# A change to a kernel

A Trainium2 kernel in raw Bass for eight cores. Each change is traced through the code before it is run; then its result is given, and at the end why.

## The inputs

From the reference program:

~~~python
kernel_name = 'mk_sandwich_d1_jaxref_1024_826f98'
def setup_inputs(seed: int = 0):
    np.random.seed(seed)
    _w = jnp.asarray
    def _L0_attn_setup():
        import math
        import jax, jax.numpy as jnp
        import numpy as np
        N_HEAD = 16
        STEP_DIM = 4
        def _make_mask(T):
            m = jnp.tril(jnp.ones((T, T), dtype=jnp.float32))
            cols = jnp.arange(T)
            keep_col = cols % STEP_DIM != STEP_DIM - 1
            return m * keep_col[None, :].astype(jnp.float32)
        key = jax.random.key(seed)
        ks = jax.random.split(key, 9)
        B, T, C = (2, 2048, 1024)
        s = 1.0 / math.sqrt(C)
        return {'x': jax.random.normal(ks[0], (B, T, C), dtype=jnp.float32), 'Wq': jax.random.normal(ks[1], (C, C), dtype=jnp.float32) * s, 'bq': jnp.zeros((C,), dtype=jnp.float32), 'Wk': jax.random.normal(ks[2], (C, C), dtype=jnp.float32) * s, 'bk': jnp.zeros((C,), dtype=jnp.float32), 'Wv': jax.random.normal(ks[3], (C, C), dtype=jnp.float32) * s, 'bv': jnp.zeros((C,), dtype=jnp.float32), 'Wp': jax.random.normal(ks[4], (C, C), dtype=jnp.float32) * s, 'bp': jnp.zeros((C,), dtype=jnp.float32)}
    _L0_attn_in = _L0_attn_setup()
    def _L0_ffn_setup():
        import jax, jax.numpy as jnp
        import numpy as np
        NUM_OPS, B, T, D = (8, 8, 512, 1024)
        key = jax.random.key(seed)
        k1, k2, k3, k4 = jax.random.split(key, 4)
        x = jax.random.normal(k1, (B, T, D), dtype=jnp.float32)
        W = jax.random.normal(k2, (NUM_OPS, D, D), dtype=jnp.float32) * 0.02
        b = jnp.zeros((NUM_OPS, D), dtype=jnp.float32)
        logits = 0.001 * jax.random.normal(k3, (NUM_OPS,), dtype=jnp.float32)
        u = jax.random.uniform(k4, (NUM_OPS,), dtype=jnp.float32, minval=1e-06, maxval=1.0 - 1e-06)
        return {'x': x, 'W': W, 'b': b, 'logits': logits, 'u': u}
    _L0_ffn_in = _L0_ffn_setup()
    _d = {
        "L0_attn_x": _L0_attn_in["x"],
        "L0_attn_Wq": _L0_attn_in["Wq"],
        "L0_attn_bq": _L0_attn_in["bq"],
        "L0_attn_Wk": _L0_attn_in["Wk"],
        "L0_attn_bk": _L0_attn_in["bk"],
        "L0_attn_Wv": _L0_attn_in["Wv"],
        "L0_attn_bv": _L0_attn_in["bv"],
        "L0_attn_Wp": _L0_attn_in["Wp"],
        "L0_attn_bp": _L0_attn_in["bp"],
        "L0_ffn_W": _L0_ffn_in["W"],
        "L0_ffn_b": _L0_ffn_in["b"],
        "L0_ffn_logits": _L0_ffn_in["logits"],
        "L0_ffn_u": _L0_ffn_in["u"],
    }
    _x0 = _d["L0_attn_x"]
    _d["L0_attn_x"] = jax.random.normal(jax.random.fold_in(jax.random.key(seed), 1), (4, 4096, 1024), dtype=_x0.dtype)
    del _x0
    return _d
~~~

## The kernel

This version passes the check below. Parts that the changes do not touch are left out, as marked.

~~~python
import numpy as np
import ml_dtypes
import concourse.bass as bass
import concourse.mybir as mybir
from concourse.bass_utils import run_bass_kernel_spmd
from concourse.bass_core_rust import IndirectOffsetOnAxis
F32 = mybir.dt.float32
BF16 = mybir.dt.bfloat16
I32 = mybir.dt.int32
AF = mybir.ActivationFunctionType
ALU = mybir.AluOpType
AX = mybir.AxisListType
B, T, C, H, D = 4, 4096, 1024, 16, 64
KT = 3072
TQ = 2048
NT = 4
EPS = 1e-5
SBUF_LOW = 2176
SBUF_HIGH = 229368
LOG8 = float(np.log(8.0))
BAND = 86
N0 = [0, 84, 170, 256, 340, 426]
DIAG = [[0], [1], [2, 5], [3, 4]]
def host_masks(r):
    m = np.zeros((128, 6, BAND), dtype=np.float32)
    for j in range(6):
        key = 128 * j + np.arange(128)
        pos = 4 * (key // 3) + key % 3
        query = 2 * (N0[j] + np.arange(BAND)) + r
        m[:, j, :] = pos[:, None] <= query[None, :]
    return np.ascontiguousarray(m.reshape(128, 6 * BAND))
def steps_of(t):
    full = [[(c, 0, 512, 0)] for c in range(6 * t)]
    diag = []
    for js in DIAG:
        off, parts = 0, []
        for j in js:
            parts.append((6 * t + j, N0[j], 512 - N0[j], off))
            off += 512 - N0[j]
        diag.append(parts)
    return full + diag
STEPS = []
FIRST, LAST = [], []
# ... lines 44 to 48 left out
NP = len(STEPS) // 2
BASE = [FIRST[8 * t] for t in range(NT)]
COUNT = [LAST[8 * t + 7] + 1 - FIRST[8 * t] for t in range(NT)]
TAIL = [12, 13, 14, 15]
def masked(s):
    k, parts = STEPS[s]
    return parts[0][0] >= 6 * (k // 8)
def unit_us(u):
    return {"K": 1.32, "Q": 1.73, "V": 1.73, "N": 0.4, "C": 0.2, "O": 1.73, "F": 1.73}[u[0]]
def proj_units(n):
    q = [("Q", n, e) for e in range(8)]
    k0, k1 = [[("K", g, e) for e in range(8)] for g in (2 * n, 2 * n + 1)]
    v0, v1 = [[("V", g, sc, eh) for sc in range(3) for eh in range(2)] for g in (2 * n, 2 * n + 1)]
    k0 = k0[:3] + [("N", "Q", n, 0)] + k0[3:6] + [("N", "Q", n, 1)] + k0[6:]
    v0 = v0[:3] + [("N", "K", 2 * n, 0)] + v0[3:5] + [("N", "K", 2 * n, 1)] + v0[5:]
    v1 = v1[:2] + [("N", "K", 2 * n + 1, 0)] + v1[2:4] + [("N", "K", 2 * n + 1, 1)] + v1[4:] + [("C", n)]
    return q + k0 + v0 + k1 + v1
def lead_units():
    t = [("T", i) for i in range(10)]
    k0, k1 = [[("K", g, e) for e in range(8)] for g in (0, 1)]
    q = [("Q", 0, e) for e in range(8)]
    v = [("V", g, sc, eh) for g in (0, 1) for sc in range(3) for eh in range(2)]
    out = t[:3] + k0[:2] + t[3:4] + k0[2:4] + t[4:5] + k0[4:6] + t[5:6] + k0[6:]
    out += k1[:1] + t[6:7] + k1[1:3] + t[7:8] + k1[3:4] + [("N", "K", 0, 0)] + k1[4:5] + t[8:9] + k1[5:7] + t[9:]
    out += k1[7:] + [("N", "K", 0, 1)] + q[:4] + [("N", "K", 1, 0)] + q[4:] + [("N", "K", 1, 1)]
    out += v[:2] + [("N", "Q", 0, 0)] + v[2:5] + [("N", "Q", 0, 1)] + v[5:8] + [("C", 0)] + v[8:]
    return out
def post_units():
    o = [[("O", s, eh) for eh in range(2)] for s in range(16)]
    f = [[("F", s, eh) for eh in range(2)] for s in range(16)]
    mid = o[0] + o[1]
    for s in range(2, 12):
        mid += o[s] + f[s - 2]
    mid += f[10] + f[11]
    return mid
# ... lines 84 to 96 left out
def whole(u):
    return (u, 0, 8 if u[0] in "KQVOF" else 1)
def step_us(s):
    return sum(w for _, _, w, _ in STEPS[s][1]) / 512
def clock(fills):
    begin, end, now = [], {}, 0.0
    for m in range(NP):
        begin.append(now)
        wide = step_us(2 * m) + step_us(2 * m + 1)
        pe = 0.2 + 0.22 * wide
        for u, c0, c1 in fills.get(m, []):
            pe += unit_us(u) * (c1 - c0) / whole(u)[2]
            end[u] = now + pe
        pe += 0.1 + 0.44 * wide
        now += max(pe, 0.2 + 1.07 * wide)
    begin.append(now)
    return begin, end
def token_tiles():
    def kv(g):
        return [("kv", 384 * g + 128 * i, g % 2, 128 * i) for i in range(3)]
    def qt(n):
        return [("q", 512 * n + 128 * i, 2, 128 * i) for i in range(4)]
    out = kv(0) + kv(1) + qt(0)
    for n in range(1, 4):
        out += qt(n) + kv(2 * n) + kv(2 * n + 1)
    return out
TILES = token_tiles()
Q_TILE = [6, 10, 20, 30]
KV_TILE = [0, 3, 14, 17, 24, 27, 34, 37]
def make_order():
    ln = {i: 5.0 + 2.7 * i for i in range(10)}
    lead, end, now = lead_units(), {}, 0.0
    for u in lead:
        if u[0] == "T":
            now = max(now, ln[u[1]] + 4.3)
        now += 0.8 if u[0] == "T" else unit_us(u)
        end[u] = now
    lead_us = now + 1.0
    ln = {i: x - lead_us for i, x in ln.items()}
    end = {u: x - lead_us for u, x in end.items()}
    fills = {}
    for t in range(3):
        fills.update(spread(proj_units(t + 1), BASE[t], COUNT[t] * 0.94))
    fills.update(spread(post_units(), BASE[3] + 1, COUNT[3] * 0.98))
    begin, fill_end = clock(fills)
    end.update(fill_end)
    start = [begin[BASE[t]] for t in range(NT)] + [begin[NP]]
    ln.update({10 + i: end["Q", 0, 7] - 2.0 + 4.0 * i for i in range(4)})
    ln.update({14 + i: end["V", 1, 1, 1] + 4.0 * i for i in range(6)})
    for t in (0, 1):
        q_free, kv_free = end["Q", t + 1, 7], end["V", 2 * t + 2, 2, 1]
        ln.update({Q_TILE[t + 2] + i: max(q_free - 4.0, ln[Q_TILE[t + 2] - 1] + 4.0) + 4.2 * i for i in range(4)})
        ln.update({KV_TILE[2 * t + 4] + i: max(kv_free - 4.0, ln[KV_TILE[2 * t + 4] - 1] + 4.0) + 4.2 * i for i in range(3)})
        ln.update({KV_TILE[2 * t + 5] + i: start[t + 1] - 2.0 + 5.0 * i for i in range(3)})
    pe, dve, act, pool, sp = [], [], [], [], []
# ... lines 152 to 168 left out
        elif u[0] in "KQ":
# ... lines 170 to 208 left out
    for i in range(40):
# ... lines 210 to 213 left out
            dve.append((x + 3.3, "apply", i))
        else:
            act.append((x + 2.4, "rstd", i))
            dve.append((x + 4.3, "apply", i))
            sp.append((x + 5.3, "feature", i))
            if i + 3 < 40:
                sp.append((x + 5.4, "token", i + 3))
    sp.append((-400.0, "consts", 0))
    for i in range(10):
        sp.append((-399.0 + i, "token", i))
    sp.append((-393.5, "consts", 1))
    for i in range(3):
        sp.append((-250.0 + i, "token", 10 + i))
    dve.append((-400.0, "fixed", 0))
    act.append((-400.0, "warm", 0))
    act.append((ln[9] + 3.0, "gumbel", 0))
    dve.append((ln[9] + 12.0, "select", 0))
# ... lines 231 to 233 left out
            act.append((x, "exp", 2 * m + a))
            if masked(2 * m + a):
                pool.append((x + 1.1, "mask", 2 * m + a))
    for k in range(32):
        x = begin[LAST[k] + 2] if LAST[k] + 2 <= NP else begin[NP] + 1.0
        dve.append((x, "ycopy", k))
        by = sp if k < 31 else act
        by.append((x + 1.4, "zrow", k))
        dve.append((x + 4.2, "zinv", k))
        by.append((x + 4.6, "zout", k))
        by.append((x + 7.6, "zback", k))
        dve.append((x + 13.5, "ynorm", k))
    at = begin[NP] + 16.0
    z_at, x_at, f_at, last_at = [0.0, 1.4, 5.2, 9.0], [2.8, 6.6, 10.4, 12.8], [15.2, 18.6, 22.0, 26.0], [17.4, 21.0, 24.5, 28.3]
    for j, s in enumerate(TAIL):
        dve.append((at + z_at[j], "tailz", s))
        act.append((at + z_at[j] + 1.4, "tailzroot", s))
        dve.append((at + x_at[j], "tailx", s))
# ... lines 252 to 266 left out
PE_Q, DVE_Q, ACT_Q, POOL_Q, SP_Q = make_order()
def numbers(queue, *kinds):
    out = {}
    for _, kind, key in queue:
        if kind in kinds:
            out[key] = len(out) + 1
    return out
UNITS = [part[0] for _, kind, part in PE_Q if kind == "unit" and part[1] == 0]
UNIT_N = {u: i + 1 for i, u in enumerate(UNITS)}
EVD_N = numbers(DVE_Q, "evict")
EVA_N = numbers(ACT_Q, "evict")
SQ_N = numbers(DVE_Q, "square")
SQUARES = list(SQ_N)
NORM_N = numbers(DVE_Q, "norm")
MASK_N = numbers(POOL_Q, "mask")
ZADD_N = numbers(DVE_Q, "zadd")
FADD_N = numbers(DVE_Q, "fadd")
BROWS = 16
def build_nc():
    nc = bass.Bass("TRN2", target_bir_lowering=False, dynamic_dma_scratch_size=2048)
    xq_d = nc.dram_tensor("xq", [TQ, C], F32, kind="ExternalInput").ap()
    xkv_d = nc.dram_tensor("xkv", [KT, C], F32, kind="ExternalInput").ap()
    wq_d = nc.dram_tensor("wq", [C, C], F32, kind="ExternalInput").ap()
    wk_d = nc.dram_tensor("wk", [C, C], F32, kind="ExternalInput").ap()
    wv_d = nc.dram_tensor("wv", [C, C], F32, kind="ExternalInput").ap()
    wp_d = nc.dram_tensor("wp", [C, C], F32, kind="ExternalInput").ap()
    bq_d = nc.dram_tensor("bq", [128, 8], F32, kind="ExternalInput").ap()
    bk_d = nc.dram_tensor("bk", [128, 8], F32, kind="ExternalInput").ap()
    bv_d = nc.dram_tensor("bv", [1, C], F32, kind="ExternalInput").ap()
    bp_d = nc.dram_tensor("bp", [1, C], F32, kind="ExternalInput").ap()
    wf_d = nc.dram_tensor("wf", [8 * C, C], F32, kind="ExternalInput").ap()
    bf_d = nc.dram_tensor("bf", [8, C], F32, kind="ExternalInput").ap()
    lu_d = nc.dram_tensor("lu", [1, 16], F32, kind="ExternalInput").ap()
    mk_d = nc.dram_tensor("mk", [128, 6 * BAND], F32, kind="ExternalInput").ap()
    out_d = nc.dram_tensor("out", [TQ, C], F32, kind="ExternalOutput").ap()
    zscr_d = nc.dram_tensor("zscr", [32, C], F32, kind="Internal").ap()
# ... lines 303 to 318 left out
    def sb(name, shape, dt):
        size = int(np.prod(shape[1:])) * (2 if dt == BF16 else 4)
        place[name] = top[0]
        top[0] += (size + 31) // 32 * 32
        assert top[0] <= SBUF_HIGH
        return nc.alloc_sbuf_tensor_at(name, shape, dt, offset=place[name])
    def over(name, shape, dt, home, skip=0):
        return nc.alloc_sbuf_tensor_at(name, shape, dt, offset=place[home] + skip)
    Ksb = sb("Ksb", [128, 8, 8, 384], BF16)
    Vsb = sb("Vsb", [128, 24, C], BF16)
    QY = sb("QY", [128, NT, 8, 512], BF16)
    wkb = sb("wkb", [128, 8, C], BF16)
    wqb = sb("wqb", [128, 8, C], BF16)
    wvb = sb("wvb", [128, 8, C], BF16)
# ... lines 333 to 338 left out
    bvb = sb("bvb", [128, C], F32)
# ... lines 340 to 356 left out
    cc = sb("cc", [128, 8], F32)
# ... lines 358 to 373 left out
    zf = over("zf", [128, C], F32, "wvb", 8192)
    ff = over("ff", [128, C], F32, "wvb", 12288)
# ... lines 376 to 384 left out
    sps = [nc.alloc_psum_tensor(f"sps{i}", [128, 2, 512], F32) for i in range(2)]
    yzs = nc.alloc_psum_tensor("yz", [128, 2, 512], F32)
    yps, zps = yzs[:, 0, :], yzs[:, 1, :]
    pjs = nc.alloc_psum_tensor("pj", [128, 2, 512], F32)
    pj = [pjs[:, i, :] for i in range(2)]
    tail_ps = [pjs[:], sps[0][:], sps[1][:], yzs[:]]
    def sem(name):
        return nc.alloc_semaphore(name=name)
    s_lead = [sem(f"s_lead{i}") for i in range(10)]
    s_tok = [sem(f"s_tok{i}") for i in range(3)]
    s_turnin = sem("s_turnin")
    s_feat = sem("s_feat")
    s_cbf = sem("s_cbf")
    s_const = sem("s_const")
    s_lu = sem("s_lu")
    s_bv = sem("s_bv")
    s_w = {(n, h): sem(f"s_{n}{h}") for n in ("wk", "wq", "wv", "wp") for h in range(2)}
# ... lines 402 to 477 left out
    def evicted(u):
        if u[0] in "KQV":
            return (s_eva, EVA_N[u]) if u in EVA_N else (s_evd, EVD_N[u])
        if u[0] == "N":
            return s_norm, NORM_N[u]
        if u[0] == "C":
            return s_cmax, u[1] + 1
        return (s_zadd, ZADD_N[u[1:]]) if u[0] == "O" else (s_fadd, FADD_N[u[1:]])
    def fm_view(i):
        _, _, slot, col = TILES[i]
        return fm[slot][:, :, col:col + 128]
    def x_of(i):
        return xs_lead[i] if i < 10 else xs_in[i % 3]
    def turn_bank(i):
        return sps[i % 2][:, (i // 2) % 2, :].bitcast(BF16).rearrange("p (c f) -> p c f", c=8)
    def tensor_engine():
        PE = nc.tensor
        def wait_tiles(first, count):
            if first < 10:
                PE.wait_ge(s_feat, first + count)
            else:
                for i in (first + count - 2, first + count - 1):
                    PE.wait_ge(s_fm[i % 2], 16 * (i // 2 - 4))
        def turnin(i):
            PE.wait_ge(s_apply, i + 1)
            if i >= 4:
                PE.wait_ge(s_feat, i - 3)
            for c in range(8):
                mm = PE.transpose(turn_bank(i)[:, c, :], tok[i % 2][:, 128 * c:128 * c + 128], cbf[:, 160:288])
            mm.then_inc(s_turnin, 1)
        def unit(part):
            u, c0, c1 = part
            n = UNIT_N[u]
            ps = pj[n % 2]
            if n > 2 and c0 == 0:
                free_sem, free_n = evicted(UNITS[n - 3])
                PE.wait_ge(free_sem, free_n)
            if u[0] == "K":
                _, g, e = u
                if e == 0 and c0 == 0:
                    wait_tiles(KV_TILE[g], 3)
                if g == 0 and e % 4 == 0:
                    PE.wait_ge(s_w["wk", e // 4], 16)
                for c in range(c0, c1):
                    mm = PE.matmul(ps[:, 0:384], wkb[:, c, 128 * e:128 * e + 128], fm[g % 2][:, c, :],
                                   start=(c == 0), stop=(c == 7))
            elif u[0] == "Q":
                _, t, e = u
                if e == 0 and c0 == 0:
                    wait_tiles(Q_TILE[t], 4)
                for c in range(c0, c1):
                    if t == 0 and e == 0 and c % 4 == 0:
                        PE.wait_ge(s_w["wq", c // 4], 16)
                    mm = PE.matmul(ps[:], wqb[:, c, 128 * e:128 * e + 128], fmQ[:, c, :],
                                   start=(c == 0), stop=(c == 7))
            elif u[0] == "V":
                _, g, sc, eh = u
                for c in range(c0, c1):
                    if (g, sc, eh) == (0, 0, 0) and c % 4 == 0:
                        PE.wait_ge(s_w["wv", c // 4], 16)
                    mm = PE.matmul(ps[:], fm[g % 2][:, c, 128 * sc:128 * sc + 128],
                                   wvb[:, c, 512 * eh:512 * eh + 512], start=(c == 0), stop=(c == 7))
# ... lines 540 to 584 left out
        def qk_ready(t):
            for u in (("K", 2 * t, 7), ("K", 2 * t + 1, 7), ("Q", t, 7)):
                ev_sem, ev_n = evicted(u)
                PE.wait_ge(ev_sem, ev_n)
        def pv(m):
            k, _ = STEPS[2 * m]
            t, hp = k // 8, k % 8
            if m == FIRST[k]:
                if hp == 0:
                    PE.wait_ge(s_evd, EVD_N["V", 2 * t + 1, 2, 1])
                if k > 0:
                    PE.wait_ge(s_ycopy, k)
            for s in (2 * m, 2 * m + 1):
                if masked(s):
                    PE.wait_ge(s_mask, MASK_N[s])
                else:
                    PE.wait_ge(s_exp, s + 1)
# ... lines 602 to 628 left out
        def tail_begin(s, eh):
            bank = tail_ps[s - 12][:, eh, :]
            PE.matmul(bank, bsel[:], brow[0][:, 512 * eh:512 * eh + 512], start=True, stop=False)
            for c in range(7):
                PE.matmul(bank, QY[:, 3, c, 128 * (s - 12):128 * (s - 11)],
                          wpb[:, c, 512 * eh:512 * eh + 512], start=False, stop=False)
        def tail_end(s, eh):
            PE.matmul(tail_ps[s - 12][:, eh, :], QY[:, 3, 7, 128 * (s - 12):128 * (s - 11)],
                      wpb[:, 7, 512 * eh:512 * eh + 512], start=False, stop=True).then_inc(s_ot, 1)
# ... lines 638 to 662 left out
        def tail_f(s):
            PE.wait_ge(s_turn[s % 2], 16 * (s // 2 + 1))
            for eh in range(2):
                bank = tail_ps[s - 12][:, eh, :]
                PE.matmul(bank, bsel[:], brow[1][:, 512 * eh:512 * eh + 512], start=True, stop=False)
                for c in range(8):
                    mm = PE.matmul(bank, ln3T[s % 2][:, c, :], wfb[:, c, 512 * eh:512 * eh + 512],
                                   start=False, stop=(c == 7))
                mm.then_inc(s_ft, 1)
        PE.wait_ge(s_cbf, 16)
        for _, kind, key in PE_Q:
# ... lines 674 to 686 left out
    def vector_engine():
        V = nc.vector
        def stats(i):
            x, st = x_of(i), lnst[:, i % 2, :]
            if i < 10:
                V.wait_ge(s_lead[i], 16)
            else:
                V.wait_ge(s_tok[i % 3], 16 * ((i - 10) // 3 + 1))
            V.bn_stats(out=st[:, 0:6], in_=x[:, 0:512]).then_inc(s_bn, 1)
            V.bn_stats(out=st[:, 6:12], in_=x[:, 512:1024]).then_inc(s_bn, 1)
            V.wait_ge(s_bn, 2 * i + 2)
            V.bn_aggr(out=st[:, 12:14], in_=st[:, 0:12]).then_inc(s_stat, 1)
        def apply(i):
            st = lnst[:, i % 2, :]
            V.wait_ge(s_rstd, i + 1)
            if i >= 12:
                V.wait_ge(s_fm[i % 2], 16 * (i // 2 - 5))
            elif i >= 2:
                V.wait_ge(s_turnin, i - 1)
            V.tensor_scalar(out=tok[i % 2][:], in0=x_of(i)[:], scalar1=st[:, 12:13], scalar2=st[:, 15:16],
                            op0=ALU.subtract, op1=ALU.mult).then_inc(s_apply, 1)
        def evict(u):
            ps = pj[UNIT_N[u] % 2]
            V.wait_ge(s_unit, UNIT_N[u])
            if u[0] == "V":
                _, g, sc, eh = u
                if u == ("V", 0, 0, 0):
                    V.wait_ge(s_bv, 16)
                V.tensor_tensor(out=Vsb[:, 3 * g + sc, 512 * eh:512 * eh + 512], in0=ps[:],
                                in1=bvb[:, 512 * eh:512 * eh + 512], op=ALU.add).then_inc(s_evd, 1)
            elif u[0] == "K":
                _, g, e = u
                V.tensor_scalar(out=Ksb[:, g, e, :], in0=ps[:, 0:384], scalar1=bkc[:, e:e + 1], scalar2=None,
                                op0=ALU.add).then_inc(s_evd, 1)
            else:
                _, t, e = u
                V.tensor_scalar(out=QY[:, t, e, :], in0=ps[:], scalar1=bqc[:, e:e + 1], scalar2=None,
                                op0=ALU.add).then_inc(s_evd, 1)
        def square(u):
            _, what, n, half = u
            ev_sem, ev_n = evicted((what, n, 4 * half + 3))
            V.wait_ge(ev_sem, ev_n)
            if SQ_N[u] > 1:
                V.wait_ge(s_unit, UNIT_N[SQUARES[SQ_N[u] - 2]])
            if what == "K":
                src = Ksb[:, n, 4 * half:4 * half + 4, :].rearrange("p e f -> p (e f)")
                V.tensor_tensor(out=ksq[:, 0:1536], in0=src, in1=src, op=ALU.mult).then_inc(s_sq, 1)
            else:
                src = QY[:, n, 4 * half:4 * half + 4, :].rearrange("p e f -> p (e f)")
                V.tensor_tensor(out=ksq[:], in0=src, in1=src, op=ALU.mult).then_inc(s_sq, 1)
        def norm(u):
            _, what, n, half = u
            ps = pj[UNIT_N[u] % 2]
            V.wait_ge(s_unit, UNIT_N[u])
            if what == "K":
                V.reduce_max(out=nkm[:, half, n:n + 1], in_=ps[:, 0:384], axis=AX.X).then_inc(s_norm, 1)
            else:
                V.reduce_max(out=nqm[:, half:half + 1], in_=ps[:], axis=AX.X).then_inc(s_norm, 1)
        def bound(n):
            V.wait_ge(s_norm, max(NORM_N["N", "K", 2 * n + 1, 1], NORM_N["N", "Q", n, 1]))
            V.reduce_max(out=dgt[:, 0:2], in_=nkm[:, :, 0:2 * n + 2], axis=AX.X).then_inc(s_bnd, 1)
            V.wait_ge(s_bnd, 4 * n + 1)
            V.tensor_tensor(out=dgt[:, 2:4], in0=dgt[:, 0:2], in1=nqm[:], op=ALU.mult).then_inc(s_bnd, 1)
            V.wait_ge(s_bnd, 4 * n + 2)
            for h in range(2):
                V.tensor_scalar(out=prodm[:, 4 * h:4 * h + 4], in0=cfs[:, 16 + 4 * h:20 + 4 * h],
                                scalar1=dgt[:, 2 + h:3 + h], scalar2=None, op0=ALU.mult).then_inc(s_bnd, 1)
        def cmax(n):
            V.wait_ge(s_unit, UNIT_N["C", n])
            V.tensor_scalar(out=cc[:], in0=pj[UNIT_N["C", n] % 2][:, 0:8], scalar1=1e-12, scalar2=None,
                            op0=ALU.max).then_inc(s_cmax, 1)
        def negate(n):
            V.wait_ge(s_croot, n + 1)
            V.tensor_scalar(out=negc[:, 8 * n:8 * n + 8], in0=cc[:], scalar1=0.5, scalar2=-1.0,
                            op0=ALU.add, op1=ALU.mult).then_inc(s_negc, 1)
        def select():
# ... lines 763 to 781 left out
        def ycopy(k):
            V.wait_ge(s_pv, LAST[k] + 1)
            if k >= 2:
                V.wait_ge(s_ynorm, k - 1)
            V.tensor_copy(out=yev[:, k % 2, :], in_=yps[:]).then_inc(s_ycopy, 1)
            V.tensor_copy(out=zev[:, k % 2, :], in_=zps[:]).then_inc(s_zcopy, 1)
        def zinv(k):
            V.wait_ge(s_zrow[k % 2], 32 * (k // 2 + 1))
            V.tensor_tensor(out=zi[:, k % 2, 0, :], in0=zr[:, k % 2, 0, :], in1=zr[:, k % 2, 1, :],
                            op=ALU.add).then_inc(s_zsum, 1)
            V.wait_ge(s_zsum, k + 1)
            V.reciprocal(out=zi[:, k % 2, 1, :], in_=zi[:, k % 2, 0, :]).then_inc(s_zinv, 1)
        def ynorm(k):
            t, hp = k // 8, k % 8
            V.wait_ge(s_zback[k % 2], 32 * (k // 2 + 1))
            V.tensor_tensor(out=QY[:, t, hp, :], in0=yev[:, k % 2, :], in1=zb[:, k % 2, :],
                            op=ALU.mult).then_inc(s_ynorm, 1)
        def zadd(key):
            s, eh = key
            u = ("O", s, eh)
            if u == ("O", 0, 0):
                V.wait_ge(s_bp, 16)
            V.wait_ge(s_unit, UNIT_N[u])
            if s > 0:
                V.wait_ge(s_x1, 2 * s - 1)
                V.wait_ge(s_zbn, 2 * s - 1 + eh)
            V.tensor_tensor(out=zf[:, 512 * eh:512 * eh + 512], in0=pj[UNIT_N[u] % 2][:],
                            in1=bpb[:, 512 * eh:512 * eh + 512], op=ALU.add).then_inc(s_zadd, 1)
        def zstat(s):
            st = zst[:, s % 2, :]
            for eh in range(2):
                V.wait_ge(s_zadd, ZADD_N[s, eh])
                V.bn_stats(out=st[:, 6 * eh:6 * eh + 6], in_=zf[:, 512 * eh:512 * eh + 512]).then_inc(s_zbn, 1)
            V.wait_ge(s_zbn, 2 * s + 2)
            V.bn_aggr(out=st[:, 12:14], in_=st[:, 0:12]).then_inc(s_zstat, 1)
        def x1(s):
            st, xt = zst[:, s % 2, :], xst[:, s % 2, :]
            V.wait_ge(s_zroot, s + 1)
            V.wait_ge(s_res[s % 4], 16 * (s // 4 + 1))
            V.scalar_tensor_tensor(out=xr[s % 4][:], in0=zf[:], scalar=st[:, 15:16], in1=xr[s % 4][:],
                                   op0=ALU.mult, op1=ALU.add).then_inc(s_x1, 1)
            V.tensor_tensor(out=sml[:, s % 4, 0:1], in0=st[:, 12:13], in1=st[:, 15:16], op=ALU.mult).then_inc(s_x1, 1)
            V.wait_ge(s_x1, 2 * s + 1)
            for eh in range(2):
                V.bn_stats(out=xt[:, 6 * eh:6 * eh + 6], in_=xr[s % 4][:, 512 * eh:512 * eh + 512]).then_inc(s_xbn, 1)
            V.wait_ge(s_xbn, 2 * s + 2)
            V.bn_aggr(out=xt[:, 12:14], in_=xt[:, 0:12]).then_inc(s_xstat, 1)
        def layer3(s):
            xt = xst[:, s % 2, :]
            V.wait_ge(s_xroot, s + 1)
            if s > 0:
                V.wait_ge(s_turn[(s - 1) % 2], 16 * ((s - 1) // 2 + 1))
            V.tensor_scalar(out=ln3[:], in0=xr[s % 4][:], scalar1=xt[:, 12:13], scalar2=xt[:, 15:16],
                            op0=ALU.subtract, op1=ALU.mult).then_inc(s_ln3, 1)
        def fadd(key):
            s, eh = key
            u = ("F", s, eh)
            if u == ("F", 0, 0):
                V.wait_ge(s_bf, 16)
            V.wait_ge(s_unit, UNIT_N[u])
            if s > 0:
                V.wait_ge(s_fin, 2 * s - 1)
            V.tensor_tensor(out=ff[:, 512 * eh:512 * eh + 512], in0=pj[UNIT_N[u] % 2][:],
                            in1=bfb[:, 512 * eh:512 * eh + 512], op=ALU.add).then_inc(s_fadd, 1)
        def fstat(s):
            st = fst[:, s % 2, :]
            for eh in range(2):
                V.wait_ge(s_fadd, FADD_N[s, eh])
                V.bn_stats(out=st[:, 6 * eh:6 * eh + 6], in_=ff[:, 512 * eh:512 * eh + 512]).then_inc(s_fbn, 1)
            V.wait_ge(s_fbn, 2 * s + 2)
            V.bn_aggr(out=st[:, 12:14], in_=st[:, 0:12]).then_inc(s_fstat, 1)
        def final(s):
            st, x = fst[:, s % 2, :], xr[s % 4]
            V.wait_ge(s_froot, s + 1)
            V.scalar_tensor_tensor(out=x[:], in0=ff[:], scalar=st[:, 15:16], in1=x[:],
                                   op0=ALU.mult, op1=ALU.add).then_inc(s_fin, 1)
            V.scalar_tensor_tensor(out=sml[:, s % 4, 1:2], in0=st[:, 12:13], scalar=st[:, 15:16],
                                   in1=sml[:, s % 4, 0:1], op0=ALU.mult, op1=ALU.add).then_inc(s_fin, 1)
            V.wait_ge(s_fin, 2 * s + 2)
            V.tensor_scalar(out=x[:], in0=x[:], scalar1=sml[:, s % 4, 1:2], scalar2=None,
                            op0=ALU.subtract).then_inc(s_done, 1)
        def tail_z(s):
            j = s - 12
            for eh in range(2):
                V.wait_ge(s_ot, 2 * j + eh + 1)
                V.bn_stats(out=tst[:, j, 6 * eh:6 * eh + 6], in_=tail_ps[j][:, eh, :]).then_inc(s_tzbn, 1)
            V.wait_ge(s_tzbn, 2 * j + 2)
            V.bn_aggr(out=tst[:, j, 12:14], in_=tst[:, j, 0:12]).then_inc(s_tzst, 1)
# ... lines 870 to 885 left out
        def tail_fs(s):
            j = s - 12
            for eh in range(2):
                V.wait_ge(s_ft, 2 * j + eh + 1)
                V.bn_stats(out=tst[:, j, 32 + 6 * eh:38 + 6 * eh], in_=tail_ps[j][:, eh, :]).then_inc(s_tfbn, 1)
            V.wait_ge(s_tfbn, 2 * j + 2)
            V.bn_aggr(out=tst[:, j, 44:46], in_=tst[:, j, 32:44]).then_inc(s_tfst, 1)
        def tail_last(s):
            j, x = s - 12, xr[s % 4]
            V.wait_ge(s_tfroot, 3 * j + 1)
            for eh in range(2):
                half = x[:, 512 * eh:512 * eh + 512]
                V.scalar_tensor_tensor(out=half, in0=tail_ps[j][:, eh, :], scalar=tst[:, j, 47:48], in1=half,
                                       op0=ALU.mult, op1=ALU.add).then_inc(s_tfin, 1)
        for _, kind, key in DVE_Q:
# ... lines 901 to 950 left out
    def scalar_engine():
        A = nc.scalar
        def rstd(i):
            st = lnst[:, i % 2, :]
            A.wait_ge(s_stat, i + 1)
            A.activation(out=st[:, 14:15], in_=st[:, 13:14], func=AF.Ln, bias=cst[:, 0:1],
                         scale=1.0).then_inc(s_logv, 1)
            A.wait_ge(s_logv, i + 1)
            A.activation(out=st[:, 15:16], in_=st[:, 14:15], func=AF.Exp, scale=-0.5).then_inc(s_rstd, 1)
        def feature(i):
            A.wait_ge(s_turnin, i + 1)
            A.activation(out=fm_view(i), in_=turn_bank(i), func=AF.Copy).then_inc(s_feat, 1)
        def zroot(s):
            st = zst[:, s % 2, :]
            A.wait_ge(s_zstat, s + 1)
            A.activation(out=st[:, 14:15], in_=st[:, 13:14], func=AF.Ln, bias=cst[:, 0:1],
                         scale=1.0).then_inc(s_zlog, 1)
            A.wait_ge(s_zlog, s + 1)
            A.activation(out=st[:, 15:16], in_=st[:, 14:15], func=AF.Exp, scale=-0.5).then_inc(s_zroot, 1)
        def x1root(s):
            st = xst[:, s % 2, :]
            A.wait_ge(s_xstat, s + 1)
            A.activation(out=st[:, 14:15], in_=st[:, 13:14], func=AF.Ln, bias=cst[:, 0:1],
                         scale=1.0).then_inc(s_xlog, 1)
            A.wait_ge(s_xlog, s + 1)
            A.activation(out=st[:, 15:16], in_=st[:, 14:15], func=AF.Exp, scale=-0.5).then_inc(s_xroot, 1)
        def froot(s):
            st = fst[:, s % 2, :]
            A.wait_ge(s_fstat, s + 1)
            A.activation(out=st[:, 14:15], in_=st[:, 13:14], func=AF.Ln, bias=cst[:, 0:1],
                         scale=1.0).then_inc(s_flog, 1)
            A.wait_ge(s_flog, s + 1)
            A.activation(out=st[:, 15:16], in_=st[:, 14:15], func=AF.Exp, scale=-0.5).then_inc(s_froot, 1)
        def evict(u):
            ps = pj[UNIT_N[u] % 2]
            if u == ("K", 0, 0):
                A.wait_ge(s_const, 48)
            A.wait_ge(s_unit, UNIT_N[u])
            if u[0] == "K":
                _, g, e = u
                A.activation(out=Ksb[:, g, e, :], in_=ps[:, 0:384], func=AF.Identity,
                             bias=bkc[:, e:e + 1], scale=1.0).then_inc(s_eva, 1)
            else:
                _, t, e = u
                A.activation(out=QY[:, t, e, :], in_=ps[:], func=AF.Identity,
                             bias=bqc[:, e:e + 1], scale=1.0).then_inc(s_eva, 1)
        def croot(n):
            A.wait_ge(s_cmax, n + 1)
            A.activation(out=cc[:], in_=cc[:], func=AF.Ln).then_inc(s_clog, 1)
            A.wait_ge(s_clog, n + 1)
            A.activation(out=cc[:], in_=cc[:], func=AF.Exp, scale=0.5, bias=cst[:, 1:2]).then_inc(s_croot, 1)
        def exp(s):
            k, parts = STEPS[s]
            wide = sum(w for _, _, w, _ in parts)
            if s == 2 * FIRST[k] and k % 8 == 0:
                A.wait_ge(s_negc, k // 8 + 1)
            A.wait_ge(s_qk, s + 1)
            if s >= 4:
                A.wait_ge(s_pv, s // 2 - 1)
            A.activation(out=Pr[:, s % 4, :, 0:wide], in_=sps[s % 2][:, :, 0:wide], func=AF.Exp,
                         bias=negc[:, k:k + 1], scale=0.125).then_inc(s_exp, 1)
        def tail_zroot(s):
            st = tst[:, s - 12, :]
            A.wait_ge(s_tzst, s - 11)
            A.activation(out=st[:, 14:15], in_=st[:, 13:14], func=AF.Ln, bias=cst[:, 0:1],
                         scale=1.0).then_inc(s_tzlog, 1)
            A.wait_ge(s_tzlog, s - 11)
            A.activation(out=st[:, 15:16], in_=st[:, 14:15], func=AF.Exp, scale=-0.5).then_inc(s_tzroot, 1)
# ... lines 1019 to 1035 left out
        def tail_froot(s):
            j, st = s - 12, tst[:, s - 12, :]
            A.wait_ge(s_tfst, j + 1)
            A.activation(out=st[:, 46:47], in_=st[:, 45:46], func=AF.Ln, bias=cst[:, 0:1],
                         scale=1.0).then_inc(s_tflog, 1)
            A.wait_ge(s_tflog, j + 1)
            A.activation(out=st[:, 47:48], in_=st[:, 46:47], func=AF.Exp, scale=-0.5).then_inc(s_tfroot, 1)
            A.wait_ge(s_tfroot, 3 * j + 1)
            A.activation(out=st[:, 51:52], in_=st[:, 44:45], func=AF.Identity, bias=st[:, 48:49],
                         scale=st[:, 47:48]).then_inc(s_tfroot, 1)
            A.wait_ge(s_tfroot, 3 * j + 2)
            A.activation(out=st[:, 52:53], in_=st[:, 51:52], func=AF.Identity, scale=-1.0).then_inc(s_tfroot, 1)
        def tail_out(s):
            j, x = s - 12, xr[s % 4]
            A.wait_ge(s_tfroot, 3 * j + 3)
            for eh in range(2):
                half = x[:, 512 * eh:512 * eh + 512]
                A.wait_ge(s_tfin, 2 * j + eh + 1)
                A.activation(out=half, in_=half, func=AF.Identity, bias=tst[:, j, 52:53],
                             scale=1.0).then_inc(s_tdone, 1)
        for _, kind, key in ACT_Q:
# ... lines 1057 to 1101 left out
            elif kind == "tailfroot":
                tail_froot(key)
            else:
                tail_out(key)
    def pool_engine():
        G = nc.gpsimd
        def load(name, dst, src, h):
            G.dma_start(out=dst[:, :, 512 * h:512 * h + 512],
                        in_=src[:, 512 * h:512 * h + 512].rearrange("(c p) f -> p c f", p=128)
                        ).then_inc(s_w[name, h], 16)
        def mask(s):
            k, parts = STEPS[s]
            G.wait_ge(s_exp, s + 1)
            for i, (c, _, _, off) in enumerate(parts):
                j = c - 6 * (k // 8)
                view = Pr[:, s % 4, :, off:off + BAND]
                op = G.tensor_tensor(out=view, in0=view, in1=mk[:, j:j + 1, :].broadcast_to([128, 2, BAND]),
                                     op=ALU.mult)
            op.then_inc(s_mask, 1)
        def load_rows(name, dst, src, h):
            G.dma_start(out=dst[:, 4 * h:4 * h + 4, :],
                        in_=src[512 * h:512 * h + 512, :].rearrange("(c p) f -> p c f", p=128)
                        ).then_inc(s_w[name, h], 16)
        def bias_row(i):
            n, b, row, rest = 6 * i, (bpb, bfb)[i], brow[i], brest[i]
            G.wait_ge((s_bp, s_bf)[i], 16)
            if i == 0:
                G.wait_ge(s_unit, UNIT_N["O", 7, 1])
            else:
                G.wait_ge(s_brow, 6)
# ... lines 1132 to 1144 left out
        def bias_select():
            G.wait_ge(s_brow, 12)
            G.memset(bsel[:], 0.0).then_inc(s_brow, 1)
            for i, p in enumerate((0, 32, 64)):
                G.wait_ge(s_brow, 13 + i)
                G.memset(bsel[p:p + 1, :], 1.0).then_inc(s_brow, 1)
            G.wait_ge(s_brow, BROWS)
        for _, kind, key in POOL_Q:
            if kind == "weights":
                load("wk", wkb, wk_d, 0)
                load("wk", wkb, wk_d, 1)
                G.wait_ge(s_w["wk", 1], 16)
                load_rows("wq", wqb, wq_d, 0)
                load_rows("wq", wqb, wq_d, 1)
                G.wait_ge(s_w["wq", 0], 16)
                load_rows("wv", wvb, wv_d, 0)
                load_rows("wv", wvb, wv_d, 1)
                G.dma_start(out=mk[:].rearrange("p j f -> p (j f)"), in_=mk_d).then_inc(s_mk, 16)
                G.wait_ge(s_mk, 16)
            elif kind == "mask":
                mask(key)
            elif kind == "biasrow":
                if key < 2:
# ... lines 1168 to 1170 left out
            elif kind == "wp":
                G.wait_ge(s_unit, UNIT_N["Q", 3, 7])
                load_rows("wp", wpb, wp_d, 0)
                load_rows("wp", wpb, wp_d, 1)
            elif kind == "wf":
                G.wait_ge(s_sel, 8)
                G.wait_ge(s_unit, UNIT_N["K", 7, 7])
                for c in range(8):
                    G.indirect_dma_start(out=wfb[:, c, :], out_offset=None, in_=wf_d,
                                         in_offset=IndirectOffsetOnAxis(gcol[:, c:c + 1], 0)
                                         ).then_inc(s_wf[c], 16)
            else:
                G.wait_ge(s_unit, UNIT_N["V", 7, 2, 1])
                G.indirect_dma_start(out=bfb[:], out_offset=None, in_=bf_d,
                                     in_offset=IndirectOffsetOnAxis(gidx[:, 0:1], 0)).then_inc(s_bf, 16)
    def sync_engine():
        S = nc.sync
        def token(i):
            what, row, _, _ = TILES[i]
            src = xkv_d if what == "kv" else xq_d
            if i < 10:
                if i == 3:
                    S.wait_ge(s_lead[0], 16)
                if i == 6:
                    S.wait_ge(s_w["wk", 1], 16)
                S.dma_start(out=x_of(i)[:], in_=src[row:row + 128, :]).then_inc(s_lead[i], 16)
            else:
                if i == 10:
                    S.wait_ge(s_w["wq", 1], 16)
                S.wait_ge(s_apply, i - 2 if i >= 13 else i % 3 + 1)
                S.dma_start(out=x_of(i)[:], in_=src[row:row + 128, :]).then_inc(s_tok[i % 3], 16)
        def feature(i):
            what, row, slot, _ = TILES[i]
            S.wait_ge(s_apply, i + 1)
            if what == "q" and row >= 512:
                S.wait_ge(s_unit, UNIT_N["Q", row // 512 - 1, 7])
            if what == "kv" and row >= 768:
                S.wait_ge(s_unit, UNIT_N["V", row // 384 - 2, 2, 1])
            S.dma_start(out=fm_view(i), in_=tok[i % 2][:], transpose=True).then_inc(s_fm[i % 2], 16)
        for _, kind, key in SP_Q:
            if kind == "token":
                token(key)
            elif kind == "consts" and key == 0:
                S.dma_start(out=cbf[:], in_=cbf_c).then_inc(s_cbf, 16)
            elif kind == "consts":
                S.dma_start(out=lub[:], in_=lu_d[0].partition_broadcast(128)).then_inc(s_lu, 16)
                S.dma_start(out=cfs[:], in_=cf_c).then_inc(s_const, 16)
                S.dma_start(out=bqc[:], in_=bq_d).then_inc(s_const, 16)
                S.dma_start(out=bkc[:], in_=bk_d).then_inc(s_const, 16)
                S.dma_start(out=bvb[:], in_=bv_d[0].partition_broadcast(128)).then_inc(s_bv, 16)
            elif kind == "feature":
                feature(key)
            elif kind == "zrow":
                S.wait_ge(s_zcopy, key + 1)
                for a in range(2):
                    S.dma_start(out=zr[:, key % 2, a, :], in_=zev[64 * a:64 * a + 64:32, key % 2, :]
# ... lines 1227 to 1275 left out
_NC_CACHE = {}
def _get_nc():
    if "nc" not in _NC_CACHE:
        _NC_CACHE["nc"] = build_nc()
    return _NC_CACHE["nc"]
# ... lines 1281 to 1284 left out
    wq = np.ascontiguousarray(np.asarray(L0_attn_Wq, dtype=np.float32))
    wk = np.ascontiguousarray(np.asarray(L0_attn_Wk, dtype=np.float32))
    wv = np.ascontiguousarray(np.asarray(L0_attn_Wv, dtype=np.float32))
# ... lines 1288 to 1321 left out
~~~

## The check

Each version is built for the chip and then run in the instruction-level simulator with its race detector on. The run must end, and the outputs must be finite and agree with the reference within bounds. A version can fail by a data race, a semaphore race, a deadlock, NaN or inf, wrong values, a read of memory that it has not written, or a refusal by the build. The simulator fills memory that was never written with NaN and refuses most reads of bytes that still belong to an earlier tile.

## Change 1, to the kernel above

~~~diff
--- before.py
+++ after.py
@@ -67,11 +67,11 @@
     t = [("T", i) for i in range(10)]
     k0, k1 = [[("K", g, e) for e in range(8)] for g in (0, 1)]
     q = [("Q", 0, e) for e in range(8)]
-    v = [("V", g, sc, eh) for g in (0, 1) for sc in range(3) for eh in range(2)]
-    out = t[:3] + k0[:2] + t[3:4] + k0[2:4] + t[4:5] + k0[4:6] + t[5:6] + k0[6:]
-    out += k1[:1] + t[6:7] + k1[1:3] + t[7:8] + k1[3:4] + [("N", "K", 0, 0)] + k1[4:5] + t[8:9] + k1[5:7] + t[9:]
-    out += k1[7:] + [("N", "K", 0, 1)] + q[:4] + [("N", "K", 1, 0)] + q[4:] + [("N", "K", 1, 1)]
-    out += v[:2] + [("N", "Q", 0, 0)] + v[2:5] + [("N", "Q", 0, 1)] + v[5:8] + [("C", 0)] + v[8:]
+    v0, v1 = [[("V", g, sc, eh) for sc in range(3) for eh in range(2)] for g in (0, 1)]
+    nk, nq = [("N", "K", g, h) for g in range(2) for h in range(2)], [("N", "Q", 0, h) for h in range(2)]
+    out = t[:3] + k0[:4] + t[3:4] + k0[4:6] + t[4:5] + k0[6:] + t[5:6] + k1[:3] + nk[:1] + k1[3:] + nk[1:2]
+    out += v0[:2] + t[6:7] + nk[2:3] + v0[2:4] + t[7:8] + nk[3:] + v0[4:] + t[8:9] + v1[:2] + t[9:]
+    out += q + v1[2:3] + nq[:1] + v1[3:4] + nq[1:] + v1[4:5] + [("C", 0)] + v1[5:]
     return out
 def post_units():
     o = [[("O", s, eh) for eh in range(2)] for s in range(16)]
@@ -124,11 +124,13 @@
 Q_TILE = [6, 10, 20, 30]
 KV_TILE = [0, 3, 14, 17, 24, 27, 34, 37]
 def make_order():
-    ln = {i: 5.0 + 2.7 * i for i in range(10)}
+    ln = {i: [5.5, 8.2, 12.0, 26.0, 28.5, 31.0, 44.0, 47.0, 50.0, 53.0][i] for i in range(10)}
+    come = {("K", 0, 0): 20.0, ("V", 0, 0, 0): 44.0, ("Q", 0, 0): 60.0}
     lead, end, now = lead_units(), {}, 0.0
     for u in lead:
         if u[0] == "T":
             now = max(now, ln[u[1]] + 4.3)
+        now = max(now, come.get(u, 0.0))
         now += 0.8 if u[0] == "T" else unit_us(u)
         end[u] = now
     lead_us = now + 1.0
@@ -141,8 +143,8 @@
     begin, fill_end = clock(fills)
     end.update(fill_end)
     start = [begin[BASE[t]] for t in range(NT)] + [begin[NP]]
-    ln.update({10 + i: end["Q", 0, 7] - 2.0 + 4.0 * i for i in range(4)})
-    ln.update({14 + i: end["V", 1, 1, 1] + 4.0 * i for i in range(6)})
+    ln.update({10 + i: end["Q", 0, 7] + [-10.0, -7.0, -1.0, 2.0][i] for i in range(4)})
+    ln.update({14 + i: end["Q", 0, 7] + 6.0 + 4.0 * i for i in range(6)})
     for t in (0, 1):
         q_free, kv_free = end["Q", t + 1, 7], end["V", 2 * t + 2, 2, 1]
         ln.update({Q_TILE[t + 2] + i: max(q_free - 4.0, ln[Q_TILE[t + 2] - 1] + 4.0) + 4.2 * i for i in range(4)})
@@ -217,11 +219,12 @@
             dve.append((x + 4.3, "apply", i))
             sp.append((x + 5.3, "feature", i))
             if i + 3 < 40:
-                sp.append((x + 5.4, "token", i + 3))
+                sp.append((x + 5.2, "token", i + 3))
     sp.append((-400.0, "consts", 0))
     for i in range(10):
         sp.append((-399.0 + i, "token", i))
-    sp.append((-393.5, "consts", 1))
+    sp.append((-396.5, "consts", 1))
+    sp.append((-393.5, "consts", 2))
     for i in range(3):
         sp.append((-250.0 + i, "token", 10 + i))
     dve.append((-400.0, "fixed", 0))
@@ -237,12 +240,12 @@
     for k in range(32):
         x = begin[LAST[k] + 2] if LAST[k] + 2 <= NP else begin[NP] + 1.0
         dve.append((x, "ycopy", k))
-        by = sp if k < 31 else act
+        by, late = (sp, 1.35) if k < 31 else (act, 1.0)
         by.append((x + 1.4, "zrow", k))
-        dve.append((x + 4.2, "zinv", k))
-        by.append((x + 4.6, "zout", k))
-        by.append((x + 7.6, "zback", k))
-        dve.append((x + 13.5, "ynorm", k))
+        dve.append((x + 4.2 * late, "zinv", k))
+        by.append((x + 4.6 * late, "zout", k))
+        by.append((x + 7.6 * late, "zback", k))
+        dve.append((x + 13.5 * late, "ynorm", k))
     at = begin[NP] + 16.0
     z_at, x_at, f_at, last_at = [0.0, 1.4, 5.2, 9.0], [2.8, 6.6, 10.4, 12.8], [15.2, 18.6, 22.0, 26.0], [17.4, 21.0, 24.5, 28.3]
     for j, s in enumerate(TAIL):
@@ -273,6 +276,17 @@
     return out
 UNITS = [part[0] for _, kind, part in PE_Q if kind == "unit" and part[1] == 0]
 UNIT_N = {u: i + 1 for i, u in enumerate(UNITS)}
+LEAD = len(lead_units()) - 10
+def bank_number(u):
+    return (UNIT_N[u] - 1) % (4 if UNIT_N[u] <= LEAD else 2)
+def banks_before():
+    last, out = {}, {}
+    for u in UNITS:
+        if bank_number(u) in last:
+            out[u] = last[bank_number(u)]
+        last[bank_number(u)] = u
+    return out
+BEFORE = banks_before()
 EVD_N = numbers(DVE_Q, "evict")
 EVA_N = numbers(ACT_Q, "evict")
 SQ_N = numbers(DVE_Q, "square")
@@ -388,6 +402,9 @@
     pjs = nc.alloc_psum_tensor("pj", [128, 2, 512], F32)
     pj = [pjs[:, i, :] for i in range(2)]
     tail_ps = [pjs[:], sps[0][:], sps[1][:], yzs[:]]
+    lead_banks = pj + [yps, zps]
+    def bank(u):
+        return lead_banks[bank_number(u)]
     def sem(name):
         return nc.alloc_semaphore(name=name)
     s_lead = [sem(f"s_lead{i}") for i in range(10)]
@@ -508,17 +525,17 @@
         def unit(part):
             u, c0, c1 = part
             n = UNIT_N[u]
-            ps = pj[n % 2]
-            if n > 2 and c0 == 0:
-                free_sem, free_n = evicted(UNITS[n - 3])
+            ps = bank(u)
+            if u in BEFORE and c0 == 0:
+                free_sem, free_n = evicted(BEFORE[u])
                 PE.wait_ge(free_sem, free_n)
             if u[0] == "K":
                 _, g, e = u
                 if e == 0 and c0 == 0:
                     wait_tiles(KV_TILE[g], 3)
-                if g == 0 and e % 4 == 0:
-                    PE.wait_ge(s_w["wk", e // 4], 16)
                 for c in range(c0, c1):
+                    if (g, e) == (0, 0) and c % 4 == 0:
+                        PE.wait_ge(s_w["wk", c // 4], 16)
                     mm = PE.matmul(ps[:, 0:384], wkb[:, c, 128 * e:128 * e + 128], fm[g % 2][:, c, :],
                                    start=(c == 0), stop=(c == 7))
             elif u[0] == "Q":
@@ -592,6 +609,10 @@
             if m == FIRST[k]:
                 if hp == 0:
                     PE.wait_ge(s_evd, EVD_N["V", 2 * t + 1, 2, 1])
+                if k == 0:
+                    for u in UNITS[LEAD - 4:LEAD]:
+                        ev_sem, ev_n = evicted(u)
+                        PE.wait_ge(ev_sem, ev_n)
                 if k > 0:
                     PE.wait_ge(s_ycopy, k)
             for s in (2 * m, 2 * m + 1):
@@ -706,7 +727,7 @@
             V.tensor_scalar(out=tok[i % 2][:], in0=x_of(i)[:], scalar1=st[:, 12:13], scalar2=st[:, 15:16],
                             op0=ALU.subtract, op1=ALU.mult).then_inc(s_apply, 1)
         def evict(u):
-            ps = pj[UNIT_N[u] % 2]
+            ps = bank(u)
             V.wait_ge(s_unit, UNIT_N[u])
             if u[0] == "V":
                 _, g, sc, eh = u
@@ -736,7 +757,7 @@
                 V.tensor_tensor(out=ksq[:], in0=src, in1=src, op=ALU.mult).then_inc(s_sq, 1)
         def norm(u):
             _, what, n, half = u
-            ps = pj[UNIT_N[u] % 2]
+            ps = bank(u)
             V.wait_ge(s_unit, UNIT_N[u])
             if what == "K":
                 V.reduce_max(out=nkm[:, half, n:n + 1], in_=ps[:, 0:384], axis=AX.X).then_inc(s_norm, 1)
@@ -753,7 +774,7 @@
                                 scalar1=dgt[:, 2 + h:3 + h], scalar2=None, op0=ALU.mult).then_inc(s_bnd, 1)
         def cmax(n):
             V.wait_ge(s_unit, UNIT_N["C", n])
-            V.tensor_scalar(out=cc[:], in0=pj[UNIT_N["C", n] % 2][:, 0:8], scalar1=1e-12, scalar2=None,
+            V.tensor_scalar(out=cc[:], in0=bank(("C", n))[:, 0:8], scalar1=1e-12, scalar2=None,
                             op0=ALU.max).then_inc(s_cmax, 1)
         def negate(n):
             V.wait_ge(s_croot, n + 1)
@@ -805,7 +826,7 @@
             if s > 0:
                 V.wait_ge(s_x1, 2 * s - 1)
                 V.wait_ge(s_zbn, 2 * s - 1 + eh)
-            V.tensor_tensor(out=zf[:, 512 * eh:512 * eh + 512], in0=pj[UNIT_N[u] % 2][:],
+            V.tensor_tensor(out=zf[:, 512 * eh:512 * eh + 512], in0=bank(u),
                             in1=bpb[:, 512 * eh:512 * eh + 512], op=ALU.add).then_inc(s_zadd, 1)
         def zstat(s):
             st = zst[:, s % 2, :]
@@ -841,7 +862,7 @@
             V.wait_ge(s_unit, UNIT_N[u])
             if s > 0:
                 V.wait_ge(s_fin, 2 * s - 1)
-            V.tensor_tensor(out=ff[:, 512 * eh:512 * eh + 512], in0=pj[UNIT_N[u] % 2][:],
+            V.tensor_tensor(out=ff[:, 512 * eh:512 * eh + 512], in0=bank(u),
                             in1=bfb[:, 512 * eh:512 * eh + 512], op=ALU.add).then_inc(s_fadd, 1)
         def fstat(s):
             st = fst[:, s % 2, :]
@@ -982,7 +1003,7 @@
             A.wait_ge(s_flog, s + 1)
             A.activation(out=st[:, 15:16], in_=st[:, 14:15], func=AF.Exp, scale=-0.5).then_inc(s_froot, 1)
         def evict(u):
-            ps = pj[UNIT_N[u] % 2]
+            ps = bank(u)
             if u == ("K", 0, 0):
                 A.wait_ge(s_const, 48)
             A.wait_ge(s_unit, UNIT_N[u])
@@ -1105,10 +1126,6 @@
                 tail_out(key)
     def pool_engine():
         G = nc.gpsimd
-        def load(name, dst, src, h):
-            G.dma_start(out=dst[:, :, 512 * h:512 * h + 512],
-                        in_=src[:, 512 * h:512 * h + 512].rearrange("(c p) f -> p c f", p=128)
-                        ).then_inc(s_w[name, h], 16)
         def mask(s):
             k, parts = STEPS[s]
             G.wait_ge(s_exp, s + 1)
@@ -1151,14 +1168,14 @@
             G.wait_ge(s_brow, BROWS)
         for _, kind, key in POOL_Q:
             if kind == "weights":
-                load("wk", wkb, wk_d, 0)
-                load("wk", wkb, wk_d, 1)
-                G.wait_ge(s_w["wk", 1], 16)
+                load_rows("wk", wkb, wk_d, 0)
+                load_rows("wk", wkb, wk_d, 1)
+                G.wait_ge(s_lead[3], 16)
+                load_rows("wv", wvb, wv_d, 0)
+                load_rows("wv", wvb, wv_d, 1)
+                G.wait_ge(s_lead[6], 16)
                 load_rows("wq", wqb, wq_d, 0)
                 load_rows("wq", wqb, wq_d, 1)
-                G.wait_ge(s_w["wq", 0], 16)
-                load_rows("wv", wvb, wv_d, 0)
-                load_rows("wv", wvb, wv_d, 1)
                 G.dma_start(out=mk[:].rearrange("p j f -> p (j f)"), in_=mk_d).then_inc(s_mk, 16)
                 G.wait_ge(s_mk, 16)
             elif kind == "mask":
@@ -1190,9 +1207,9 @@
             src = xkv_d if what == "kv" else xq_d
             if i < 10:
                 if i == 3:
-                    S.wait_ge(s_lead[0], 16)
+                    S.wait_ge(s_w["wk", 1], 16)
                 if i == 6:
-                    S.wait_ge(s_w["wk", 1], 16)
+                    S.wait_ge(s_w["wv", 1], 16)
                 S.dma_start(out=x_of(i)[:], in_=src[row:row + 128, :]).then_inc(s_lead[i], 16)
             else:
                 if i == 10:
@@ -1212,12 +1229,13 @@
                 token(key)
             elif kind == "consts" and key == 0:
                 S.dma_start(out=cbf[:], in_=cbf_c).then_inc(s_cbf, 16)
+            elif kind == "consts" and key == 2:
+                S.dma_start(out=bvb[:], in_=bv_d[0].partition_broadcast(128)).then_inc(s_bv, 16)
             elif kind == "consts":
                 S.dma_start(out=lub[:], in_=lu_d[0].partition_broadcast(128)).then_inc(s_lu, 16)
                 S.dma_start(out=cfs[:], in_=cf_c).then_inc(s_const, 16)
                 S.dma_start(out=bqc[:], in_=bq_d).then_inc(s_const, 16)
                 S.dma_start(out=bkc[:], in_=bk_d).then_inc(s_const, 16)
-                S.dma_start(out=bvb[:], in_=bv_d[0].partition_broadcast(128)).then_inc(s_bv, 16)
             elif kind == "feature":
                 feature(key)
             elif kind == "zrow":
~~~

### Trace

1. Hunks in order.
- `lead_units`: new PE order; V units of group 0 come ahead of T6 to T9, Q after T9.
- `make_order` top: new `ln` for tiles 0-9, a `come` floor, new `ln` for tiles 10-19.
- SP order: token time 5.4 becomes 5.2; consts split into 1 and 2.
- The z chain: for k < 31 the offsets of zinv, zout, zback and ynorm are multiplied by 1.35.
- `LEAD`, `bank_number`, `BEFORE`, `bank(u)`: four PSUM banks (pj0, pj1, yps, zps) in the lead, two afterwards.
- `unit`, `evict`, `norm`, `cmax`, `zadd`, `fadd`: use `bank(u)`; wk waits go by c; `pv` gains four waits at k == 0.
- Pool and SP: wk by rows; load order wk, wv, wq with s_lead[3] and s_lead[6]; tokens 3 and 6 wait on wk1 and wv1; bvb moves to consts 2.

2. Bank rotation. The lead has 16 K, 8 Q, 12 V, 6 N and 1 C, so `LEAD` = 43. n = 1..4 take banks 0..3; n = 5 returns to bank 0 with `BEFORE` = n 1; n = 40, 41, 42, 43 take banks 3, 0, 1, 2. n = 44 gives 43 % 2 = 1, freed by n = 42; n = 45 gives bank 0, freed by n = 41. The producer and every printed reader call the same `bank(u)`. Turn banks lie in `sps`, which is apart from pj and yz.

3. Could attention write yps or zps while a lead unit still holds one? `for u in UNITS[LEAD - 4:LEAD]:` waits for n = 40..43, the last users of all four banks. Earlier users were released through `BEFORE`. The body of rowsum is left out; if it follows pv(0) on PE it inherits these waits. This closes as far as printed. At the tail the parity of banks is swapped: n = 219 and 220 are F(11,0) and F(11,1). Bank 0 formerly held F(11,1), so any sufficient wait for bank 0 was already the last `s_fadd` count and covers both banks. The wait itself is in the part of tail_o left out.

4. Weights and tokens: is there a cycle? Pool issues wk0 and wk1, then waits `s_lead[3]`; SP token 3 waits `s_w["wk", 1]`; wv follows; token 6 waits `s_w["wv", 1]`; then s_lead[6] frees wq, and token 10 waits wq1. The chain runs one way. K(0,0) waits wk0 at c = 0 and wk1 at c = 4, so every row chunk is present before any K reads it; later K units follow on PE. The row loads cast on the gpsimd queue, where the Trainium skill's DMA page puts casting DMAs.

5. Constants: could a DVE evict read bkc early? In the printed lines only ACT has such a wait, `A.wait_ge(s_const, 48)`, at K(0,0). With four banks, n = 2, 3, 4 no longer depend on the evict of n = 1. Whether these go to ACT or DVE is in left-out lines of make_order; if on ACT, the wait precedes them in its strict FIFO. Undecided, and no fault follows from printed lines. bvb is guarded by `V.wait_ge(s_bv, 16)` at V(0,0,0), the first V in the new order also.

6. Lead order on DVE. apply(9) at 56.3 waits `s_turnin` 8, that is T7. Before T7 on PE stand nk2 (n = 21), V(0,1,0) (n = 22, frees on n = 18, a norm) and V(0,1,1) (n = 23, frees on n = 19, the evict of V(0,0,0), whose unit ends near 51). Those DVE entries belong before 56.3 by the unit times, though their exact append lines are left out. stats(i + 2) against apply(i): ln differences are 6.5, 17.8, 16.5, 5.0 and so on, all above 3.3, so slot i % 2 of lnst is not overwritten before use.

7. Tiles 10-13: ln is Q07 end -10, -7, -1, +2. apply(12) lands at +3.3 and waits s_fm[0] 16 from feature(10), which SP has at -4.7. Token 13 at -4.8 waits s_apply 11, and apply(10) is at -5.7 with no wait on SP work behind it. token(i + 3) and feature(i) wait for the same `s_apply` count, i + 1, so their swap adds no dependency. No cycle here.

8. The z chain. ycopy has `V.wait_ge(s_ynorm, k - 1)` for k >= 2: ycopy(k) needs ynorm(k - 2), on the same DVE queue. The Trainium skill's PSUM page calls the VectorE queue strict FIFO. So the queue must put ynorm(k - 2) ahead of ycopy(k), which in time means x_k - x_{k-2} > 13.5 × 1.35 = 18.225. Formerly 13.5 sufficed. Does every k keep that distance?

9. Pair times in t = 0. Each k has 4 steps, two pairs: widths 512 + 428 = 940 (1.836) and 428 + 428 = 856 (1.672). Fill work is 16 × 1.32 + 20 × 1.73 + 6 × 0.4 + 0.2 = 58.3 us over COUNT[0] × 0.94 = 15.04 pairs, about 3.88 per pair if spread evenly; spread itself is left out. PE time is 0.3 + 0.66 × width + fill: 5.39 for a first pair, 5.28 for a second. A middle k, say 4 after 2, covers four filled pairs: 21.3 > 18.225. It closes there.

10. The end of t = 0: x_5 = begin[LAST[5] + 2] = begin[13], x_7 = begin[17]. Between lie pairs 13, 14, 15 and 16.
- Pair 13: 5.28. Pair 14: 5.39.
- Pair 15 lies beyond nearly all fills: 0.2 + 1.07 × 1.672 = 1.99.
- Pair 16 is t = 1: width 2, fill 58.3 / 37.6 = 1.55, so 0.3 + 1.32 + 1.55 = 3.17.
The sum is 15.83. It exceeds 13.5, which agrees with the passing version, but is below 18.225. Thus `("ycopy", 7)` has time x_5 + 15.83 and `("ynorm", 5)` has x_5 + 18.225: ycopy(7) stands first.

11. Consequence. ycopy(7) waits s_ynorm >= 6. ynorm(0) to ynorm(4) give 5; the sixth increment is ynorm(5), behind it on the same queue. VectorE stops for ever; pv(8) then waits `s_ycopy` 8, and PE, ACT and Pool follow. Could granularity of spread add 2.4 us to those four pairs? A unit is at most 1.73, and the 0.94 factor is there to empty the last pair, so it is unlikely though not excluded. A reorder in the left-out end of make_order could also change it.

12. Other k. x_8 - x_6 covers pairs 15 to 21: 1.99 + 6 waits of about 3.1, near 20.8, above 18.225. For t >= 1 each k has five or more pairs, so two k span about 30 us or more. Only k = 7 breaks.

13. Weighing: banks, weights and tile order close by the printed waits; bkc ordering and rowsum rest on unseen lines. The first fault met is the DVE order of ycopy(7) before ynorm(5), fixed when the queues are made and so the same on every run. The forecast is a deadlock, with the left-out spread and sort as the remaining doubt.

Verdict before the run: it deadlocks (chance of passing: 30 in 100).

### Result

The version deadlocked.

~~~text
DeadlockException: Deadlock detected!
simulate(): machine quiescent with 5 timeline(s) still parked — deadlock:
  Core 0: DVE waits for an instruction of its own.
  Core 0: DVE is stuck at I-7504 (EventSemaphore, just before kernel.py:807): s_ynorm (Sem172) is 5 and must be >= 6. DVE I-7512 (TensorTensor, kernel.py:818) would add 1, but comes 8 instructions after this wait, on the same engine; 26 more instructions would add to it.
  Core 0: PL is stuck at I-10588 (EventSemaphore, just before kernel.py:1135): s_exp (Sem160) is 36 and must be >= 39. ACT I-9003 (Activation, kernel.py:1031) would add 1, but comes 2 instructions after I-9001, where ACT is stuck; 379 more instructions would add to it.
  Core 0: ACT is stuck at I-9001 (EventSemaphore, just before kernel.py:1031): s_qk (Sem159) is 36 and must be >= 37. PE I-1485 (Matmult, kernel.py:599) would add 1, but comes 18 instructions after I-1467, where PE is stuck; 379 more instructions would add to it.
  Core 0: PE is stuck at I-1467 (EventSemaphore, just before kernel.py:631): s_ycopy (Sem163) is 7 and must be >= 8. DVE I-7505 (TensorCopy, kernel.py:807) would add 1, but comes 1 instruction after I-7504, where DVE is stuck; 24 more instructions would add to it.
  Core 0: SP is stuck at I-11059 (EventSemaphore, just before kernel.py:1248): s_zinv (Sem168) is 6 and must be >= 7. DVE I-7510 (Reciprocal, kernel.py:814) would add 1, but comes 6 instructions after I-7504, where DVE is stuck; 25 more instructions would add to it.
~~~

## Trying a fix

Steps 10 and 11 found it: I-7504 is the wait of `ycopy(7)` for `s_ynorm` 6, and I-7512 is `ynorm(5)`, 8 instructions later on DVE. The repair must sort `ynorm(k)` ahead of `ycopy(k + 2)`; only the factor on the `ynorm` line breaks that.

~~~diff
--- before.py
+++ after.py
@@ -246,5 +246,5 @@
         by.append((x + 4.6 * late, "zout", k))
         by.append((x + 7.6 * late, "zback", k))
-        dve.append((x + 13.5 * late, "ynorm", k))
+        dve.append((x + 13.5, "ynorm", k))
     at = begin[NP] + 16.0
     z_at, x_at, f_at, last_at = [0.0, 1.4, 5.2, 9.0], [2.8, 6.6, 10.4, 12.8], [15.2, 18.6, 22.0, 26.0], [17.4, 21.0, 24.5, 28.3]
~~~

The `begin` times come from `fills`, which the change leaves alone, so 13.5 should again put each `ynorm(k)` before `ycopy(k + 2)`, as in the passing version. The delayed `zback` stands at 7.6 × 1.35 = 10.26, still ahead of 13.5, so the z chain keeps its order. What remains is the unseen part: a race on the tail's banks, whose parity changed, could have been hidden by the deadlock. That weighs less than the closed order. Chance of passing: 80 in 100.

The patched version passed the check.

The run confirms that `ynorm` at x + 13.5 clears the deadlock and that no race lay behind it in the simulator; the patched version was not run on a chip. It cures the fault by queue order and removes no wait. It gives up the later `ynorm` place for every k < 31, though by the counts of steps 10 and 12, which assume an even spread, only `ynorm(5)` stood too late, while the factor stays on `zinv`, `zout` and `zback`.

## Why change 1 failed

Since `ycopy(k)` has `V.wait_ge(s_ynorm, k - 1)` for k >= 2, `ynorm(k - 2)` must precede it on the DVE queue. Before the change only modelled times kept that order: the offset 13.5 was smaller than the shortest time from `ycopy(k)` to `ycopy(k + 2)`, 15.83 by the estimate of step 10, and 18.225 is larger.

A chip would hang too (not run): the Trainium skill's PSUM page makes the VectorE queue strict FIFO, so the wait cannot be passed.

The trace in hindsight. The forecast was right, by the real cause. Steps 8, 10 and 11 decided it, and recounting 15.83 against 18.225 holds.

Step 11 is false in "pv(8) then waits `s_ycopy` 8": `pv` takes a pair number. Each k of t = 0 has two pairs, so k = 8 starts at pair 16 and the call is `pv(16)`; `pv(8)` belongs to k = 4 and waits for 4.

Step 5 is wrong on n = 2: the old `if n > 2 and c0 == 0:` gave n = 2 no wait, so only n = 3, and n = 4 behind it on PE, depended on the evict of n = 1. Step 1 is also loose: only the first two V units of group 0 stand before T6, and the other four stand between T6 and T8. Neither bears on the deadlock.

Steps 9 and 10 rested on an even spread, which is left out; the message confirms the resulting order. Steps 3, 5 and 6 also left points to unseen lines. The patched version keeps those bank, constant and lead-order edits and passes, which settles them for the simulator only.

To carry over. When modelled times that order an engine's queue are shifted, check at the shortest spacing, here the unfilled end of t = 0, that each increment still precedes the later wait on that same queue which needs it.
